# A change to a kernel

A Trainium2 kernel in raw Bass. Each change is traced through the code before it is run; then its result is given, and at the end why.

## The inputs

From the reference program:

~~~python
kernel_name = 'mk_dlrm_tower_d1_rec_b0c5f4'
~~~

The reference program's inputs, by name, type and shape:

~~~text
dense_ctx: float32 [1024, 16]
ids: int32 [1024, 5]
tbl_0: float32 [1000, 1024]
tbl_1: float32 [1000, 1024]
tbl_2: float32 [10000, 1024]
tbl_3: float32 [1000, 1024]
tbl_4: float32 [10000, 1024]
W_top1: float32 [4112, 512]
b_top1: float32 [512]
W_top2: float32 [512, 256]
b_top2: float32 [256]
W_top3: float32 [256, 1]
L0_rec_W0: float32 [10, 1024, 1024]
L0_rec_b0: float32 [10, 1024]
L0_rec_G0w: float32 [4, 1024, 4]
L0_rec_G0b: float32 [4, 4]
L0_rec_Gs0w: float32 [1024, 10]
L0_rec_Gs0b: float32 [10]
L0_rec_W1: float32 [10, 1024, 1024]
L0_rec_b1: float32 [10, 1024]
L0_rec_G1w: float32 [4, 1024, 4]
L0_rec_G1b: float32 [4, 4]
~~~

## The kernel

This version passes the check below. Parts that the changes do not touch are left out, as marked.

~~~python
from contextlib import ExitStack
import numpy as np
import concourse.bass as bass
from concourse import mybir
B, D, T, NE = 1024, 1024, 4, 10
P = 128
HALVES, N = 2, 512
KT = D // P
NBT = N // P
EXPERTS = (8, 9, 0, 1, 2, 3, 4, 5, 6, 7)
DENSE = 16
TOP1, TOP2 = 512, 256
MT1, MT2 = TOP1 // P, TOP2 // P
STEP = 2 * KT
NG = T
LOGIT_ROWS = 66
ONES_ROW = 32
U_SH0, U_T0, U_SH1, U_DENSE = 0, STEP, STEP * (T + 1), STEP * (T + 2)
U_T1 = U_DENSE + 2
U_T1N = U_T1 + STEP
HALF_UNITS = U_T1N + (T - 1) * (STEP + MT1) + MT1
EUNITS = 2 * STEP * (T + 1)
HALF_STEPS = 2 * (T + 1) + T
GATED = 2 * T + 1
PAIRS = 8 * (T + 1) + 8 * T
BCASTS = 2 + 6 * T + 4 * T
GATE_LOADS = 16 + 32 * 2 * T
DENSE_COLS = TOP1 // 2 + N
Q4 = 4
ROWSETS = 5 * NBT
RAW = 4
def build(nc, ids, dense_t, tbl_0, tbl_1, tbl_2, tbl_3, tbl_4, w0, w1, w_top, w_dense, w_top2, w_top3,
          b0, b1, b_top1, b_top2, gs_w, g_w, g_b, comb_s, comb_t, gs_b, ident_in, out):
    f32, f32r, i32 = mybir.dt.float32, mybir.dt.float32r, mybir.dt.int32
    ALU, ACT, AX = mybir.AluOpType, mybir.ActivationFunctionType, mybir.AxisListType
    tables = (tbl_0, tbl_1, tbl_2, tbl_3, tbl_4)
    ctx = ExitStack()
    with ctx:
        def sb(name, shape, dt=f32):
            return ctx.enter_context(nc.sbuf_tensor(name, shape, dt))
        def bank(name):
            return ctx.enter_context(nc.psum_tensor(name, [P, N], f32))
        def sem(name):
            return ctx.enter_context(nc.semaphore(name))
        slots = sb("slots", [P, 5 * KT, N])
        act_hi = sb("act_hi", [P, KT, N], f32r)
        act_lo = sb("act_lo", [P, KT, N], f32r)
        eo_sh = sb("eo_sh", [P, 2 * KT, N])
# ... lines 49 to 57 left out
        gate_t = gw[0:12, :, :].rearrange("p k n -> p (k n)")[:, 0:N]
        comb = sb("comb", [ONES_ROW + 1, NE + NG])
        comb_sh, comb_tk = comb[:, 0:NE], comb[:, NE:]
        lg = sb("lg", [P, NBT, NE])
        small = sb("small", [P, 2 * NBT + 2])
        mx, rs, warm = small[:, 0:NBT], small[:, NBT:2 * NBT], small[:, 2 * NBT:]
        gsh = sb("gsh", [P, NBT, NE])
        g6 = sb("g6", [P, NBT, 6])
        g12 = sb("g12", [P, NBT, LOGIT_ROWS], f32r)
        pick = sb("pick", [12, 6], f32r)
        ident = prod[:, 0, 0:P]
        ident_r = sb("ident_r", [P, P], f32r)
        idx = sb("idx", [P, ROWSETS * HALVES * Q4], i32)
        bias0 = sb("bias0", [P, NE * KT])
        bias1 = sb("bias1", [P, NE * KT])
        tower_c = sb("tower_c", [P, MT1 + 2 * MT2])
        bias_t1, bias_t2, w3 = tower_c[:, 0:MT1], tower_c[:, MT1:MT1 + MT2], tower_c[:, MT1 + MT2:]
        main = [bank(f"main{i}") for i in range(2)]
        gps = [bank(f"gps{i}") for i in range(2)]
        top = [bank(f"top{i}") for i in range(MT1)]
        consts_in = sem("consts_in")
        idx_in = sem("idx_in")
        raw_in = [sem(f"raw_in{i}") for i in range(RAW)]
        dctx_in = [sem(f"dctx_in{i}") for i in range(2)]
        gw_in = sem("gw_in")
        ident_rdy = sem("ident_rdy")
        x_in = [sem(f"x_in{i}") for i in range(2)]
        idx_rdy = sem("idx_rdy")
        y_out = sem("y_out")
        hi_split = sem("hi_split")
        lo_split = sem("lo_split")
        act_hi_rdy = sem("act_hi_rdy")
        act_lo_rdy = sem("act_lo_rdy")
        act_free = sem("act_free")
        unit_done = sem("unit_done")
        evac_done = sem("evac_done")
        x_done = sem("x_done")
        pair_done = sem("pair_done")
        sh_done = sem("sh_done")
        gw_rdy = sem("gw_rdy")
        gw_step = sem("gw_step")
# ... lines 99 to 108 left out
        chain = sem("chain")
        h1_rdy = sem("h1_rdy")
        t2_done = sem("t2_done")
        h2_rdy = sem("h2_rdy")
        y_done = sem("y_done")
        y_rdy = sem("y_rdy")
        pre_rdy = sem("pre_rdy")
        block = ctx.enter_context(nc.Block())
        def rows(g):
            return (4, g) if g < NBT else (g // NBT - 1, g % NBT)
        def stage(g):
            return eo_b[:, 2 * (g % 2):2 * (g % 2) + 2, :].rearrange("p a (s n) -> p (a s) n", s=2)
        def places(h):
            return h * HALF_UNITS, h * (HALF_UNITS + 2)
        def steps(h):
            return h * HALF_STEPS, h * (HALF_STEPS + 1)
        @block.sync
        def _(sp):
            def unit(src, i, slot, U, parts=P, cols=KT * P):
                if not isinstance(U, int) or U >= RAW:
                    sp.wait_ge(hi_split, U - RAW + 1)
                    sp.wait_ge(lo_split, U - RAW + 1)
                sp.dma_start(raw[0:parts, slot, 0:cols],
                             src[bass.ds(i, 1), 0:parts, :].rearrange("a p n -> p (a n)"))\
                    .then_inc(raw_in[slot], 16)
            def stream(src, first, count, U, off, start=0):
                with sp.Fori(start, count // RAW) as i:
                    for c in range(RAW):
                        unit(src, first + i * RAW + c, (off + c) % RAW, U + i * RAW + c)
            def gate_load(g, q):
                sp.wait_ge(gw_rdy, q)
                sp.wait_ge(lt_done, q)
                sp.dma_start(gw_raw[:, 0:KT * NG], g_w[bass.ds(g, 1), :, :].rearrange("a p n -> p (a n)"))\
                    .then_inc(gw_in, 16)
                sp.dma_start(comb_tk[ONES_ROW:ONES_ROW + 1, :], g_b[bass.ds(g, 1), :]).then_inc(gw_in, 16)
            def top2(h, U):
                for d in range(2):
                    unit(w_top2, d, (U + d) % RAW, U + d, cols=2 * TOP2)
            def gated_stream(src, first, U, off, g, q, start=0):
                stream(src, first, STEP // 2, U, off, start)
                gate_load(g, q)
                stream(src, first + STEP // 2, STEP // 2, U + STEP // 2, off)
            for q in range(Q4):
                sp.dma_start(idx[q * 32:(q + 1) * 32, :], ids).then_inc(idx_in, 16)
            sp.dma_start(ident, ident_in).then_inc(ident_rdy, 16)
            sp.dma_start(gw_raw[:, :], gs_w).then_inc(gw_in, 16)
            for h in range(HALVES):
                (first, base), gated = places(h), h * GATED
                if h == 0:
                    for c in range(RAW):
                        unit(w0, c, c, c)
                gated_stream(w0, 0, first, first % RAW, 0, gated + 1, start=1 if h == 0 else 0)
                if h:
                    top2(h - 1, first + STEP)
                with sp.Fori(0, T) as t:
                    gated_stream(w0, STEP + t * STEP, base + U_T0 + t * STEP, 0, t + 1, gated + 2 + t)
                stream(w1, 0, STEP, base + U_SH1, 0)
                for d in range(2):
                    slot = (U_DENSE + d) % RAW
                    unit(w_dense, d, slot, base + U_DENSE + d, parts=DENSE, cols=TOP1 // 2)
                    sp.dma_start(raw[0:DENSE, slot, TOP1 // 2:DENSE_COLS], dense_t[:, h * N:(h + 1) * N])\
                        .then_inc(dctx_in[d], 16)
                off = U_T1 % RAW
                gated_stream(w1, STEP, base + U_T1, off, T + 1, gated + T + 2)
                with sp.Fori(0, T - 2) as t:
                    gated_stream(w1, 2 * STEP + t * STEP, base + U_T1N + t * (STEP + MT1), off, T + 2 + t,
                                 gated + T + 3 + t)
                    stream(w_top, t * MT1, MT1, base + U_T1N + STEP + t * (STEP + MT1), off)
                late = base + U_T1N + (T - 2) * (STEP + MT1)
                stream(w1, STEP * T, STEP // 2, late, off)
                if h + 1 < HALVES:
                    sp.wait_ge(gw_rdy, gated + GATED)
                    sp.dma_start(gw_raw[:, :], gs_w).then_inc(gw_in, 16)
                stream(w1, STEP * T + STEP // 2, STEP // 2, late + STEP // 2, off)
                stream(w_top, (T - 2) * MT1, MT1, late + STEP, off)
                stream(w_top, (T - 1) * MT1, MT1, late + STEP + MT1, off)
            top2(HALVES - 1, late + STEP + 2 * MT1)
        @block.gpsimd
        def _(pool):
            pool.wait_ge(idx_rdy, Q4)
            for h in range(HALVES):
                if h:
                    pool.wait_ge(pair_done, h * PAIRS)
                for g in range(ROWSETS):
                    t, bt = rows(g)
                    if g >= 2:
                        pool.wait_ge(x_done, h * ROWSETS + g - 1)
                    for s in range(Q4):
                        c = ((t * HALVES + h) * NBT + bt) * Q4 + s
                        pool.indirect_dma_start(
                            stage(g)[:, s, :], None, tables[t].rearrange("v (q n) -> (v q) n", q=Q4),
                            bass.IndirectOffsetOnAxis(ap=idx[:, c:c + 1], axis=0)).then_inc(x_in[g % 2], 16)
        @block.tensor
        def _(pe):
            def three(dst, lhs_hi, lhs_lo, rhs_hi, rhs_lo, start, stop):
                nc.tensor.matmul(dst, lhs_hi, rhs_hi, start=start, stop=False)
                nc.tensor.matmul(dst, lhs_hi, rhs_lo, start=False, stop=False)
                return nc.tensor.matmul(dst, lhs_lo, rhs_hi, start=False, stop=stop)
            def unit(dst, slot, U, S=None, last=False, start=True, stop=True, between=None):
                pe.wait_ge(hi_split, U + 1)
                pe.wait_ge(lo_split, U + 1)
                for k in range(KT):
                    if S is not None:
                        pe.wait_ge(act_hi_rdy, S * KT + k + 1)
                        pe.wait_ge(act_lo_rdy, S * KT + k + 1)
                    w = slice(k * P, (k + 1) * P)
                    mm = three(dst[:, :], w_hi[:, slot, w], w_lo[:, slot, w], act_hi[:, k, :], act_lo[:, k, :],
                               start and k == 0, stop and k == KT - 1)
                    if k == KT - 1:
                        mm.then_inc(unit_done, 1)
                    elif last:
                        mm.then_inc(act_free, 1)
                    if between:
                        between(k)
            def expert(u, U, E, **more):
                if not isinstance(E, int) or E >= 2:
                    pe.wait_ge(evac_done, E - 1)
                unit(main[u % 2], u % 2, U, **more)
            def logits(Q):
                def emit(k):
                    if k == 0:
                        pe.wait_ge(gw_rdy, Q + 1)
                        if not isinstance(Q, int) or Q:
                            pe.wait_ge(gt_evac, Q)
                    nc.tensor.matmul(gps[0][0:LOGIT_ROWS, :], gw[:, k, :], act_hi[:, k, :],
                                     start=(k == 0), stop=False, skip_group_check=True)
                    mm = nc.tensor.matmul(gps[0][0:LOGIT_ROWS, :], gw[:, k, :], act_lo[:, k, :],
                                          start=False, stop=(k == KT - 1), skip_group_check=True)
                    if k == KT - 1:
                        mm.then_inc(logit_done, 1)
                return emit
            def turn_logits(Q, R, shared):
                adder, n = (comb_sh, NE) if shared else (comb_tk, NG)
                def emit(k):
                    if k != 3:
                        return
                    pe.wait_ge(logit_evac, Q + 1)
                    pe.wait_ge(gw_in, shared if shared else gate_row(Q))
                    if not isinstance(R, int) or R:
                        pe.wait_ge(gb_rdy, R)
                    for bt in range(NBT):
                        mm = nc.tensor.matmul(gps[1][:, bt * n:(bt + 1) * n],
                                              logit_t[:, bt * P:(bt + 1) * P], adder, start=True, stop=True)
                    mm.then_inc(lt_done, 1)
                return emit
            def gate_row(Q):
                return gate_in_base[0] + Q * 32
            gate_in_base = [0]
            def turn_gates(Q):
                pe.wait_ge(g12_rdy, Q + 1)
                for bt in range(NBT):
                    mm = nc.tensor.matmul(gps[0][0:LOGIT_ROWS, bt * P:(bt + 1) * P], g12[:, bt, :], ident_r[:, :],
                                          start=True, stop=True)
                mm.then_inc(gt_done, 1)
            def broadcast(Q, R, order, places):
                def emit(k):
                    for n in [i for i, at in enumerate(places) if at == k]:
                        if n == 0:
                            pe.wait_ge(gt_evac, Q + 1)
                        if n >= 2:
                            pe.wait_ge(gb_rdy, R + n - 1)
                        j = order[n]
                        nc.tensor.matmul(gps[1 - n % 2][:, :], pick[:, j:j + 1].broadcast_to([12, P]),
                                         gate_t, start=True, stop=True).then_inc(bc_done, 1)
                return emit
# ... lines 274 to 279 left out
                def third(k):
                    if k == 1:
                        turn_gates(Q)
                    bc(k)
# ... lines 284 to 291 left out
            def tower(U, S, stop=False):
                for m in range(MT1):
                    unit(top[m], m % 2, U + m, S=S if m == 0 else None, last=(m == MT1 - 1),
                         start=False, stop=stop)
            def tower2(h, U, S, banks):
                for d in range(2):
                    pe.wait_ge(hi_split, U + d + 1)
                    pe.wait_ge(lo_split, U + d + 1)
                    for c in range(2):
                        k = 2 * d + c
                        pe.wait_ge(act_hi_rdy, S * KT + 2 * (k + 1))
                        pe.wait_ge(act_lo_rdy, S * KT + 2 * (k + 1))
                        for m in range(MT2):
                            w = slice((c * MT2 + m) * P, (c * MT2 + m + 1) * P)
                            mm = three(banks[m][:, :], w_hi[:, d, w], w_lo[:, d, w], act_hi[:, k, :], act_lo[:, k, :],
                                       k == 0, k == MT1 - 1)
                            if k == MT1 - 1 and m == 0:
                                mm.then_inc(t2_done, 1)
                    mm.then_inc(unit_done, 1)
                for k in range(MT2):
                    pe.wait_ge(h2_rdy, h * MT2 + k + 1)
                    mm = nc.tensor.matmul(banks[2][0:1, :], w3[:, k:k + 1], eo_b[:, k, :],
                                          start=(k == 0), stop=(k == MT2 - 1))
                    if k == 0:
                        mm.then_inc(act_free, KT - 1)
                mm.then_inc(y_done, 1)
            pe.wait_ge(pre_rdy, 1)
            for h in range(HALVES):
                (first, u0), (sf, s0), e0, q0, r0 = places(h), steps(h), h * EUNITS, h * GATED, h * BCASTS
                gate_in_base[0] = h * GATE_LOADS + 16 - q0 * 32
                gated_step(first, e0, sf, q0, r0, [4, 5], shared=h * GATE_LOADS + 16)
                if h:
                    tower2(h - 1, first + STEP, s0, top)
                with pe.Fori(0, T) as t:
                    gated_step(u0 + U_T0 + t * STEP, e0 + STEP + t * STEP, s0 + 1 + t, q0 + 1 + t, r0 + 2 + t * 6,
                               [4, 0, 2, 3, 5, 1])
                u, e = u0 + U_SH1, e0 + (T + 1) * STEP
                expert(0, u, e, S=s0 + T + 1)
                expert(1, u + 1, e + 1)
                with pe.Fori(0, 6) as i:
# ... lines 332 to 335 left out
                if h:
                    pe.wait_ge(y_rdy, h)
                for d in range(2):
                    U = u0 + U_DENSE + d
                    pe.wait_ge(hi_split, U + 1)
                    pe.wait_ge(lo_split, U + 1)
                    for c in range(2):
                        w = slice(c * P, (c + 1) * P)
                        mm = three(top[2 * d + c][:, :], w_hi[0:DENSE, d, w], w_lo[0:DENSE, d, w],
                                   w_hi[0:DENSE, d, TOP1 // 2:DENSE_COLS], w_lo[0:DENSE, d, TOP1 // 2:DENSE_COLS], True, False)
                    mm.then_inc(unit_done, 1)
                own = [0, 2, 3, 1]
                e, s, q, r = e + STEP, s0 + T + 2, q0 + T + 1, r0 + 2 + 6 * T
# ... lines 349 to 357 left out
                tower(u + STEP + MT1, s + 2, stop=True)
            pe.wait_ge(evac_done, HALVES * EUNITS)
            tower2(HALVES - 1, u + STEP + 2 * MT1, s + 3, main + gps)
        @block.scalar
        def _(act):
            def split_hi(slot, rawslot, turn, parts=P, cols=KT * P):
                act.wait_ge(raw_in[rawslot], turn * 16 + 16)
                nc.scalar.activation(w_hi[0:parts, slot, 0:cols], raw[0:parts, rawslot, 0:cols], ACT.Copy)\
                    .then_inc(hi_split, 1)
            def evacuate(src, dst, bias):
                nc.scalar.activation(dst, src, ACT.Relu, bias=bias).then_inc(evac_done, 1)
            def hand_over(S, chunk, ks, U):
                for k in ks:
                    if not isinstance(S, int) or S:
                        if k < KT - 1:
                            act.wait_ge(act_free, (S - 1) * (KT - 1) + k + 1)
                        else:
                            act.wait_ge(unit_done, U)
                    nc.scalar.activation(act_hi[:, bass.ds(k, 1), :], slots[:, bass.ds(chunk + k, 1), :],
                                         ACT.Copy).then_inc(act_hi_rdy, 1)
            def gate_copies(R, first, last, order, Pb):
                for n in range(first, last):
                    act.wait_ge(bc_done, R + n + 1)
                    if n == first > 0:
                        act.wait_ge(pair_done, Pb)
                    nc.scalar.activation(gate_b[:, order[n], :], gps[1 - n % 2][:, :], ACT.Copy).then_inc(gb_rdy, 1)
            def gate_slot(j, Q, R, rows_, order, Pb):
# ... lines 385 to 393 left out
                if j == 2:
                    act.wait_ge(gt_done, Q + 1)
                    if not isinstance(R, int) or R:
                        act.wait_ge(bc_done, R)
                    nc.scalar.activation(gate_t, gps[0][0:12, :], ACT.Copy).then_inc(gt_evac, 1)
                    if not isinstance(Pb, int) or Pb > 8:
                        act.wait_ge(pair_done, Pb - 4)
                    gate_copies(R, 0, n, order, Pb)
                if j == 3:
                    gate_copies(R, n, len(order), order, Pb)
            def step(U, V, off, dest, bias, gates=None):
                for j in range(1, STEP - 1):
                    if j == 1 and gates:
                        gate_slot(0, *gates)
                    act.wait_ge(unit_done, U + j)
                    split_hi((j + 1) % 2, (off + j + 1) % RAW, V + (off + j + 1) // RAW)
                    dest_wait(dest, j - 1)
                    evacuate(main[(j - 1) % 2][:, :], dest(j - 1), bias(j - 1))
                    if gates:
                        gate_slot(j, *gates)
            def dest_wait(dest, u):
                if u in dest.waits:
                    for s_, v in dest.waits[u]:
                        act.wait_ge(s_, v)
            def shared_dest(waits):
                def dest(u):
                    return eo_sh[:, u, :]
                dest.waits = waits
                return dest
            def task_dest(t, S, Pb):
                def dest(u):
                    if u < KT:
                        return slots[:, bass.ds(t * KT + u, 1), :]
                    return eo_b[:, bass.ds(u % 4, 1), :]
                dest.waits = {
                    0: [(act_lo_rdy, (S + 1) * KT)],
                    KT: [(pair_done, Pb)],
                    KT + 4: [(pair_done, Pb + 5)],
                    KT + 6: [(pair_done, Pb + 6)],
                }
                return dest
            def biases(tile, first):
                return lambda u: tile[:, bass.ds(first + u, 1)]
            def change(U, V, off, dest, bias, S, chunk, shared=None):
                act.wait_ge(unit_done, U - 1)
                split_hi(0, off % RAW, V)
# ... lines 440 to 447 left out
                act.wait_ge(unit_done, U)
                dest_wait(dest, STEP - 1)
                evacuate(main[1][:, :], dest(STEP - 1), bias(STEP - 1))
                split_hi(1, (off + 1) % RAW, V + (off + 1) // RAW)
                if shared:
                    act.wait_ge(sh_done, shared + 3)
                    hand_over(S, chunk, (6, 7), U)
            def first_step_out(h, U, dest, bias, S):
                V, off = U // RAW, U % RAW
                act.wait_ge(unit_done, U - 1)
                split_hi(0, off, V)
                evacuate(main[0][:, :], dest(STEP - 2), bias(STEP - 2))
                act.wait_ge(x_done, (h + 1) * ROWSETS)
                if h == 0:
                    hand_over(S, 0, range(KT), U)
                else:
                    first_outputs(h - 1, S - 1, top)
                act.wait_ge(unit_done, U)
                split_hi(1, off + 1, V)
                evacuate(main[1][:, :], dest(STEP - 1), bias(STEP - 1))
                if h == 0:
                    return
                V, off = (U + 2) // RAW, (U + 2) % RAW
                act.wait_ge(unit_done, U + 1)
                split_hi(0, off, V)
                second_outputs(h - 1, U, top)
                split_hi(1, off + 1, V)
                for k in range(KT):
                    nc.scalar.activation(act_hi[:, k, :], slots[:, k, :], ACT.Copy).then_inc(act_hi_rdy, 1)
                result(h - 1, top)
            def first_sums(h):
                act.wait_ge(pair_done, (h + 1) * PAIRS)
                for m in range(MT1):
                    act.wait_ge(unit_done, places(h + 1)[0] + (2 if h else 0) - MT1 + m + 1)
                    nc.scalar.activation(gate_b[:, m, :], top[m][:, :], ACT.Relu, bias=bias_t1[:, m:m + 1])\
                        .then_inc(h1_rdy, 1)
            def first_outputs(h, S, banks):
                for k in range(MT1):
                    act.wait_ge(h1_rdy, h * MT1 + k + 1)
                    act.wait_ge(act_free, (S - 1) * (KT - 1) + k + 1)
                    nc.scalar.activation(act_hi[:, k, :], gate_b[:, k, :], ACT.Copy).then_inc(act_hi_rdy, 2)
            def second_outputs(h, U, banks):
                for m in range(MT2):
                    if m == 0:
                        act.wait_ge(t2_done, h + 1)
                    else:
                        act.wait_ge(unit_done, U + 2)
                    nc.scalar.activation(eo_b[:, m, :], banks[m][:, :], ACT.Relu, bias=bias_t2[:, m:m + 1])\
                        .then_inc(h2_rdy, 1)
            def result(h, banks):
                act.wait_ge(y_done, h + 1)
                act.wait_ge(lt_done, (h + 1) * GATED + (h + 1 < HALVES))
                nc.scalar.activation(logit_t[0:1, :], banks[2][0:1, :], ACT.Copy).then_inc(y_rdy, 1)
                act.wait_ge(y_rdy, h + 1)
                act.dma_start(out[h:h + 1, :], logit_t[0:1, :]).then_inc(y_out, 16)
                act.wait_ge(y_out, 16 * (h + 1))
            def tower_slots(U, V, off, S, chunk, needs=None, last=False):
                for j in (1, 2):
                    act.wait_ge(unit_done, U + j)
                    split_hi((j + 1) % 2, (off + j + 1) % RAW, V + (off + j + 1) // RAW)
                act.wait_ge(unit_done, U + 3)
                split_hi(0, off, V + 1)
                if last:
                    return
                if needs:
                    act.wait_ge(*needs)
                hand_over(S, chunk, range(KT), U + 4)
                act.wait_ge(unit_done, U + 4)
                split_hi(1, (off + 1) % RAW, V + 1 + (off + 1) // RAW)
            for dst, src in ((bias0, b0), (bias1, b1), (bias_t1, b_top1), (bias_t2, b_top2), (w3, w_top3)):
                act.dma_start(dst[:, :], src).then_inc(consts_in, 16)
            act.dma_start(comb_sh[0:ONES_ROW, :], comb_s).then_inc(consts_in, 16)
            act.dma_start(comb_sh[ONES_ROW:ONES_ROW + 1, :], gs_b).then_inc(consts_in, 16)
            act.dma_start(comb_tk[0:ONES_ROW, :], comb_t).then_inc(consts_in, 16)
            act.wait_ge(chain, 4)
            nc.scalar.activation(warm[:, 1:2], warm[:, 0:1], ACT.Exp)
            split_hi(0, 0, 0)
            split_hi(1, 1, 0)
            act.wait_ge(x_done, NBT)
            hand_over(0, 4 * KT, range(KT), 0)
            act.wait_ge(pre_rdy, 1)
            act.wait_ge(consts_in, 16 * 8)
            for h in range(HALVES):
                (first, u0), (sf, s0), q0, r0, p0 = places(h), steps(h), h * GATED, h * BCASTS, h * PAIRS
                v0 = u0 // RAW
                dest, bias = shared_dest({0: [(pair_done, p0)]} if h else {}), biases(bias0, 0)
                step(first, first // RAW, first % RAW, dest, bias, (q0, r0, 2 * NE, [4, 5], p0))
                first_step_out(h, first + STEP, dest, bias, s0 + 1)
                def task0(t, shared=None):
                    U, V = u0 + U_T0 + t * STEP, (u0 + U_T0) // RAW + t * (STEP // RAW)
                    S, Pb = s0 + 1 + t, p0 + 8 + t * 8
                    dest, bias = task_dest(t, S, Pb), biases(bias0, STEP + t * STEP)
                    step(U, V, 0, dest, bias, (q0 + 1 + t, r0 + 2 + t * 6, 2 * NG, [4, 0, 2, 3, 5, 1], Pb))
                    change(U + STEP, V + STEP // RAW, 0, dest, bias, S + 1, (t + 1) * KT, shared=shared)
# ... lines 542 to 544 left out
                U, S = u0 + U_SH1, s0 + T + 1
                V = U // RAW
# ... lines 547 to 570 left out
                def task1(n, last=False):
                    t, Sn, Pn, Ut, Vt = n + 1, S + 1 + n * 2, Pb + 8 + n * 8, Un + n * both, Vn + n * (both // RAW)
                    dest, bias = task_dest(t, Sn, Pn), biases(bias1, STEP + t * STEP)
                    step(Ut, Vt, off, dest, bias, (Q + 1 + n, R + 4 + n * 4, 2 * NG, own, Pn))
                    change(Ut + STEP, Vt + STEP // RAW, off, dest, bias, Sn + 1, (t - 1) * KT)
                    tower_slots(Ut + STEP, Vt + STEP // RAW, off, Sn + 2, (t if last else t + 1) * KT,
                                needs=(pair_done, Pn + 8) if last else None)
                with act.Fori(0, T - 2) as n:
                    task1(n)
                task1(T - 2, last=True)
                U = Un + (T - 1) * both
                if h + 1 < HALVES:
                    tower_slots(U, U // RAW, off, steps(h + 1)[0], 4 * KT,
                                needs=(x_done, (h + 1) * ROWSETS + NBT))
                    first_sums(h)
            tower_slots(U, U // RAW, off, None, None, last=True)
            first_sums(HALVES - 1)
            S, U = s0 + HALF_STEPS, U + MT1
            first_outputs(HALVES - 1, S, main + gps)
            act.wait_ge(unit_done, U)
            split_hi(1, (off + 1) % RAW, U // RAW + (off + 1) // RAW)
            second_outputs(HALVES - 1, U, main + gps)
            result(HALVES - 1, main + gps)
        @block.vector
        def _(dve):
            class Count:
                start, n = 0, 0
            links = Count()
            def link(ins):
                links.n += 1
                ins.then_inc(chain, 1)
                return links.start + links.n
            def after(value):
                dve.wait_ge(chain, value)
            def split_lo(U, slot, rawslot, turn, parts=P, cols=KT * P):
                dve.wait_ge(raw_in[rawslot], turn * 16 + 16)
                dve.wait_ge(hi_split, U + 1)
                nc.vector.tensor_tensor(w_lo[0:parts, slot, 0:cols], raw[0:parts, rawslot, 0:cols],
                                        w_hi[0:parts, slot, 0:cols], ALU.subtract).then_inc(lo_split, 1)
            def hand_over(S, chunk, ks):
                for k in ks:
                    dve.wait_ge(act_hi_rdy, S * KT + k + 1)
                    nc.vector.tensor_tensor(act_lo[:, bass.ds(k, 1), :], slots[:, bass.ds(chunk + k, 1), :],
                                            act_hi[:, bass.ds(k, 1), :], ALU.subtract).then_inc(act_lo_rdy, 1)
            def split_gates(q_in, Q, n, R):
                dve.wait_ge(gw_in, q_in)
                if not isinstance(Q, int) or Q:
                    dve.wait_ge(logit_done, Q)
                    dve.wait_ge(gb_rdy, R)
                src = gw_raw[:, 0:KT * n].rearrange("p (k n) -> p k n", k=KT)
                nc.vector.tensor_copy(gw[:, :, 0:n], src).then_inc(gw_step, 1)
                dve.wait_ge(gw_step, Q + 1)
                nc.vector.tensor_tensor(gw[:, :, n:2 * n], src, gw[:, :, 0:n], ALU.subtract).then_inc(gw_rdy, 1)
            def softmax(Q, n, shared_at=None):
                t = slice(0, n)
                dve.wait_ge(lt_done, Q + 1)
                ps = gps[1][:, 0:NBT * n].rearrange("p (b n) -> p b n", b=NBT)
                after(link(nc.vector.tensor_reduce(mx[:, :], ps, AX.X, ALU.max)))
                nc.vector.tensor_tensor(lg[:, :, t], ps, mx[:, :, None].broadcast_to([P, NBT, n]),
                                        ALU.subtract).then_inc(shift_rdy, 1)
                dve.wait_ge(exp_rdy, Q + 1)
                after(link(nc.vector.tensor_reduce(mx[:, :], lg[:, :, t], AX.X, ALU.add)))
                after(link(nc.vector.reciprocal(rs[:, :], mx[:, :])))
# ... lines 634 to 645 left out
            def gate(j):
                return gate_b[:, j:j + 1, :].broadcast_to([P, 2, N])
            def gating(kind, t, E, R, Pb, shb=None):
# ... lines 649 to 651 left out
                def pair(first, p):
                    return slots[:, bass.ds(first * KT + 2 * p, 2), :]
                def sh(x, p):
                    return eo_sh[:, x * KT + 2 * p:x * KT + 2 * p + 2, :]
                def out_of_psum(u):
                    dve.wait_ge(evac_done, E + u + 2)
                def mul(dst, src, j, name, needs):
                    dve.wait_ge(gb_rdy, R + order.index(j) + 1)
                    for n in needs:
                        wait(n)
                    seen[name] = (chain, link(nc.vector.tensor_tensor(dst, src, gate(j), ALU.mult)))
                def add(dst, x, needs, name, signal=None):
                    for n in needs:
                        wait(n)
                    ins = nc.vector.tensor_tensor(dst, dst, x, ALU.add)
                    if signal is None:
                        signal = (chain, link(ins))
                    else:
                        ins.then_inc(signal[0], 1)
                    seen[name] = signal
                def wait(name):
                    if name in seen:
                        dve.wait_ge(*seen[name])
                if not isinstance(Pb, int) or Pb:
                    seen["tmp read"] = (pair_done, Pb)
                def a_ops(p):
                    done = (pair_done, Pb + p + 1)
                    if kind == "shared":
                        def first():
                            out_of_psum(2 * p)
                            dve.wait_ge(gb_rdy, R + 1)
                            nc.vector.tensor_tensor(pair(4, p), sh(0, p), gate(4), ALU.mult).then_inc(pair_done, 1)
                        return [first]
                    a = pair(t, p)
# ... lines 686 to 702 left out
                def b_ops(p):
                    done = (pair_done, Pb + 5 + p)
                    def gated_first(then):
                        dve.wait_ge(pair_done, Pb + p + 1)
                        then()
                    if kind == "shared":
                        return [lambda: (out_of_psum(KT + 2 * p), mul(tmp, sh(1, p), 5, "sh", ["tmp read"])),
                                lambda: gated_first(lambda: add(pair(4, p), tmp, ["sh"], "tmp read", done))]
                    b = eo_b[:, 2 * (p % 2):2 * (p % 2) + 2, :]
                    own = lambda: gated_first(lambda: add(pair(t, p), b, ["own"], "own done", done))
                    if kind == "layer1":
                        return [lambda: (out_of_psum(KT + 2 * p), mul(b, b, 1, "own", [])), own]
                    return [lambda: (out_of_psum(KT + 2 * p), mul(tmp, b, 5, "sh", ["tmp read"])),
                            lambda: add(pair(4, p), tmp, ["sh"], "tmp read", (sh_done, shb + p + 1)),
                            lambda: mul(b, b, 1, "own", ["sh"]), own]
                return a_ops, b_ops
            def transpose_rows(h, g):
                t, bt = rows(g)
                before = h * (ROWSETS // 2) + g // 2
                dve.wait_ge(x_in[g % 2], 16 * Q4 * (before + 1))
                for s in range(Q4):
                    at = bt * P + s * 32
                    ins = nc.vector.transpose(slots[:, t * KT:(t + 1) * KT, at:at + 32], stage(g)[:, s, :])
                ins.then_inc(x_done, 1)
            def run(ops):
                for op in ops:
                    op()
            def step(U, V, off, ops=None, gates=None, split=None, plan=None, late=(), x=None):
                sets = iter(range(NBT, ROWSETS))
                queue = []
                if plan:
                    for p in range(4):
# ... lines 735 to 756 left out
            def change(U, V, off, S, chunk, ops, shared=False):
                split_lo(U, 0, off, V)
                b2, b3 = ops[1](2), ops[1](3)
                if shared:
                    hand_over(S, chunk, range(0, 6))
                    run(b3[:2])
                    hand_over(S, chunk, (6, 7))
                    split_lo(U + 1, 1, off + 1, V)
                    return b2[2:] + b3[2:]
                hand_over(S, chunk, range(KT))
                split_lo(U + 1, 1, off + 1, V)
                run(b2 + b3)
            def tower_slots(U, V, off, S, chunk, last=False, x=None):
                for j in (1, 2):
                    split_lo(U + j + 1, (j + 1) % 2, (off + j + 1) % RAW, V + (off + j + 1) // RAW)
                    if x is not None:
                        transpose_rows(x, 2 * j - 2)
                        transpose_rows(x, 2 * j - 1)
                split_lo(U + 4, 0, off, V + 1)
                if not last:
                    hand_over(S, chunk, range(KT))
                    split_lo(U + 5, 1, (off + 1) % RAW, V + 1 + (off + 1) // RAW)
            def first_outputs(S):
                for k in range(MT1):
                    dve.wait_ge(act_hi_rdy, S * KT + 2 * (k + 1))
                    nc.vector.tensor_tensor(act_lo[:, k, :], gate_b[:, k, :], act_hi[:, k, :], ALU.subtract)\
                        .then_inc(act_lo_rdy, 2)
            def loop_links(i, per):
                begun = links.start + links.n
                links.start, links.n = begun + i * per, 0
                return begun
            def end_links(begun, turns, per):
                assert links.n == per, (links.n, per)
                links.start, links.n = begun + turns * per, 0
            nc.vector.memset(gw[:, :, :].bitcast(f32), 0.0).then_inc(chain, 1)
            nc.vector.memset(logit_t[:, :], 1.0).then_inc(chain, 1)
            nc.vector.memset(g6[:, :, :], 0.0).then_inc(chain, 1)
            nc.vector.memset(warm[:, :], 0.0).then_inc(chain, 1)
            nc.vector.memset(g12[:, :, :].bitcast(f32), 0.0).then_inc(chain, 1)
            links.n = 5
            after(5)
            dve.wait_ge(idx_in, 16 * Q4)
            for q in range(Q4):
                part = idx[q * 32:(q + 1) * 32, :]
                nc.vector.tensor_scalar(part, part, float(Q4), float(q), ALU.mult, ALU.add).then_inc(idx_rdy, 1)
            dve.wait_ge(ident_rdy, 16)
            after(link(nc.vector.tensor_tensor(pick[:, :], prod[0:12, 0, 0:6], prod[0:12, 0, 6:12], ALU.add)))
            nc.vector.tensor_copy(ident_r[:, :], ident).then_inc(pre_rdy, 1)
            dve.wait_ge(pre_rdy, 1)
            split_gates(16, 0, NE, 0)
            split_lo(0, 0, 0, 0)
            split_lo(1, 1, 1, 0)
            for g in range(NBT):
                transpose_rows(0, g)
            hand_over(0, 4 * KT, range(KT))
            plan0 = [3, 3, 3, 3, 4, 3, 3, 3, 4, 3, 2, 2]
            plan0_last = plan0[:10] + [3, 3]
            for h in range(HALVES):
                (first, u0), (sf, s0), e0, q0, r0, p0 = \
                    places(h), steps(h), h * EUNITS, h * GATED, h * BCASTS, h * PAIRS
                gin = h * GATE_LOADS + 16
                ops = gating("shared", 4, e0, r0, p0)
                step(first, first // RAW, first % RAW, ops, (q0, NE), (gin + 32, q0 + 1, NG, r0 + 2), x=h)
                U = first + STEP
                if h == 0:
                    change(U, U // RAW, U % RAW, s0 + 1, 0, ops)
                else:
# ... lines 824 to 828 left out
                def task0(t, plan, last=False):
                    U, V = u0 + U_T0 + t * STEP, (u0 + U_T0) // RAW + t * (STEP // RAW)
                    ops = gating("layer0", t, e0 + STEP + t * STEP, r0 + 2 + t * 6, p0 + 8 + t * 8,
                                 h * 4 * T + t * 4)
                    step(U, V, 0, ops, (q0 + 1 + t, NG, t * 2), (gin + 64 + t * 32, q0 + 2 + t, NG, r0 + 8 + t * 6),
                         plan)
                    return change(U + STEP, V + STEP // RAW, 0, s0 + 2 + t, (t + 1) * KT, ops, shared=last)
# ... lines 836 to 840 left out
                U = u0 + U_SH1
                step(U, U // RAW, 0, late=left)
                D0, U, off = u0 + U_DENSE, u0 + U_T1, U_T1 % RAW
                V, S = U // RAW, s0 + T + 2
                dve.wait_ge(dctx_in[0], 16 * (h + 1))
                split_lo(D0, 0, 0, D0 // RAW, parts=DENSE, cols=DENSE_COLS)
                hand_over(S, 0, range(KT))
                dve.wait_ge(dctx_in[1], 16 * (h + 1))
                split_lo(D0 + 1, 1, 1, D0 // RAW, parts=DENSE, cols=DENSE_COLS)
                split_lo(U, 0, off, V)
# ... lines 851 to 857 left out
                def task1(n, split, last=False):
                    t, Sn, Ut, Vt = n + 1, S + 1 + n * 2, Un + n * both, Vn + n * (both // RAW)
                    ops = gating("layer1", t, E + STEP + n * STEP, R + 4 + n * 4, Pb + 8 + n * 8)
                    step(Ut, Vt, off, ops, (Q + 1 + n, NG), split)
                    change(Ut + STEP, Vt + STEP // RAW, off, Sn + 1, (t - 1) * KT, ops)
                    tower_slots(Ut + STEP, Vt + STEP // RAW, off, Sn + 2, (t if last else t + 1) * KT)
# ... lines 864 to 870 left out
                U = Un + (T - 1) * both
# ... lines 872 to 879 left out
def _quarters(w):
    e, _, n = w.shape
    return w.reshape(e, Q4, KT, 32, n).transpose(0, 2, 1, 3, 4).reshape(e, D, n)
def _units(w, strips):
    e, k, _ = w.shape
    return np.ascontiguousarray(
        w.reshape(e, k // P, P, strips, P).transpose(0, 3, 2, 1, 4).reshape(e * strips, P, k))
def kernel(dense_ctx, ids, tbl_0, tbl_1, tbl_2, tbl_3, tbl_4, W_top1, b_top1, W_top2, b_top2, W_top3,
# ... lines 888 to 890 left out
    from concourse.bass_utils import run_bass_kernel_spmd as run
    a = {k: np.asarray(v) for k, v in locals().items() if k not in ("bacc", "run")}
    order = list(EXPERTS)
    def kt_cols(w):
        k, n = w.shape
        return np.ascontiguousarray(w.reshape(k // P, P, n).transpose(1, 0, 2).reshape(P, -1))
    def per_part(v):
        return np.ascontiguousarray(v.reshape(-1, P).T)
    def combine(n):
        c = np.zeros((ONES_ROW, n), np.float32)
        c[np.arange(2 * n), np.arange(2 * n) % n] = 1.0
        return c
    w_top1 = a["W_top1"]
    laid = {
        "ids": np.ascontiguousarray(a["ids"].T.reshape(ROWSETS * HALVES * Q4, 32).T),
        "dense_t": np.ascontiguousarray(a["dense_ctx"].T),
        "tbl_0": a["tbl_0"], "tbl_1": a["tbl_1"], "tbl_2": a["tbl_2"], "tbl_3": a["tbl_3"], "tbl_4": a["tbl_4"],
        "w0": _units(_quarters(a["L0_rec_W0"][order]), KT),
        "w1": _units(a["L0_rec_W1"][order], KT),
        "w_top": _units(w_top1[:T * D].reshape(T, D, TOP1), MT1),
        "w_dense": np.ascontiguousarray(w_top1[T * D:].reshape(DENSE, 2, TOP1 // 2).transpose(1, 0, 2)),
        "w_top2": np.ascontiguousarray(
            a["W_top2"].reshape(2, 2, P, TOP2).transpose(0, 2, 1, 3).reshape(2, P, 2 * TOP2)),
        "w_top3": per_part(a["W_top3"]),
        "b0": per_part(a["L0_rec_b0"][order]), "b1": per_part(a["L0_rec_b1"][order]),
        "b_top1": per_part(a["b_top1"]), "b_top2": per_part(a["b_top2"]),
        "gs_w": kt_cols(_quarters(a["L0_rec_Gs0w"][None])[0]),
# ... lines 918 to 924 left out
    args = {n: nc.dram_tensor(f"in_{n}", v.shape, mybir.dt.from_np(v.dtype), kind="ExternalInput").ap()
            for n, v in laid.items()}
    y = nc.dram_tensor("y", (HALVES, N), mybir.dt.float32, kind="ExternalOutput").ap()
# ... lines 928 to 931 left out
~~~

## The check

Each version is built for the chip and then run in the instruction-level simulator with its race detector on. The run must end, and the outputs must be finite and agree with the reference within bounds. A version can fail by a data race, a semaphore race, a deadlock, NaN or inf, wrong values, a read of memory that it has not written, or a refusal by the build. The simulator fills memory that was never written with NaN and refuses most reads of bytes that still belong to an earlier tile.

## Change 1, to the kernel above

~~~diff
--- before.py
+++ after.py
@@ -28,6 +28,7 @@
 DENSE_COLS = TOP1 // 2 + N
 Q4 = 4
 ROWSETS = 5 * NBT
+IDX = NBT + (ROWSETS * HALVES - NBT) * Q4
 RAW = 4
 def build(nc, ids, dense_t, tbl_0, tbl_1, tbl_2, tbl_3, tbl_4, w0, w1, w_top, w_dense, w_top2, w_top3,
           b0, b1, b_top1, b_top2, gs_w, g_w, g_b, comb_s, comb_t, gs_b, ident_in, out):
@@ -67,7 +68,7 @@
         pick = sb("pick", [12, 6], f32r)
         ident = prod[:, 0, 0:P]
         ident_r = sb("ident_r", [P, P], f32r)
-        idx = sb("idx", [P, ROWSETS * HALVES * Q4], i32)
+        idx = sb("idx", [P, IDX], i32)
         bias0 = sb("bias0", [P, NE * KT])
         bias1 = sb("bias1", [P, NE * KT])
         tower_c = sb("tower_c", [P, MT1 + 2 * MT2])
@@ -83,6 +84,10 @@
         ident_rdy = sem("ident_rdy")
         x_in = [sem(f"x_in{i}") for i in range(2)]
         idx_rdy = sem("idx_rdy")
+        x0_in = [sem(f"x0_in{i}") for i in range(NBT)]
+        x0_even = sem("x0_even")
+        x0_odd = sem("x0_odd")
+        x0_turned = sem("x0_turned")
         y_out = sem("y_out")
         hi_split = sem("hi_split")
         lo_split = sem("lo_split")
@@ -118,6 +123,14 @@
             return (4, g) if g < NBT else (g // NBT - 1, g % NBT)
         def stage(g):
             return eo_b[:, 2 * (g % 2):2 * (g % 2) + 2, :].rearrange("p a (s n) -> p (a s) n", s=2)
+        def set_no(h, g):
+            return h * ROWSETS + g - NBT
+        whole = [eo_sh[:, 2 * i:2 * i + 2, :].rearrange("p a n -> p (a n)") for i in range(NBT)]
+        ordered = [eo_sh[:, KT + 2 * i:KT + 2 * i + 2, :].rearrange("p a n -> p (a n)") for i in range(NBT)]
+        def by_order(i):
+            return (ordered[i].rearrange("p (k q c) -> p k q c", k=KT, q=Q4),
+                    whole[i].rearrange("p (q k c) -> p k q c", q=Q4, k=KT))
+        x0_bank = [main[0], gps[0], main[1], gps[1]] + top
         def places(h):
             return h * HALF_UNITS, h * (HALF_UNITS + 2)
         def steps(h):
@@ -148,8 +161,7 @@
                 stream(src, first, STEP // 2, U, off, start)
                 gate_load(g, q)
                 stream(src, first + STEP // 2, STEP // 2, U + STEP // 2, off)
-            for q in range(Q4):
-                sp.dma_start(idx[q * 32:(q + 1) * 32, :], ids).then_inc(idx_in, 16)
+            sp.dma_start(idx[:, :], ids).then_inc(idx_in, 16)
             sp.dma_start(ident, ident_in).then_inc(ident_rdy, 16)
             sp.dma_start(gw_raw[:, :], gs_w).then_inc(gw_in, 16)
             for h in range(HALVES):
@@ -185,16 +197,20 @@
             top2(HALVES - 1, late + STEP + 2 * MT1)
         @block.gpsimd
         def _(pool):
+            pool.wait_ge(idx_in, 16)
+            for bt in range(NBT):
+                pool.indirect_dma_start(whole[bt], None, tbl_4, bass.IndirectOffsetOnAxis(ap=idx[:, bt:bt + 1], axis=0))\
+                    .then_inc(x0_in[bt], 16)
             pool.wait_ge(idx_rdy, Q4)
             for h in range(HALVES):
                 if h:
                     pool.wait_ge(pair_done, h * PAIRS)
-                for g in range(ROWSETS):
+                for g in range(0 if h else NBT, ROWSETS):
                     t, bt = rows(g)
-                    if g >= 2:
-                        pool.wait_ge(x_done, h * ROWSETS + g - 1)
+                    if set_no(h, g) >= 2 and g >= 2:
+                        pool.wait_ge(x_done, set_no(h, g) - 1)
                     for s in range(Q4):
-                        c = ((t * HALVES + h) * NBT + bt) * Q4 + s
+                        c = NBT + ((t * HALVES + (h if t < T else 0)) * NBT + bt) * Q4 + s
                         pool.indirect_dma_start(
                             stage(g)[:, s, :], None, tables[t].rearrange("v (q n) -> (v q) n", q=Q4),
                             bass.IndirectOffsetOnAxis(ap=idx[:, c:c + 1], axis=0)).then_inc(x_in[g % 2], 16)
@@ -315,7 +331,16 @@
                     if k == 0:
                         mm.then_inc(act_free, KT - 1)
                 mm.then_inc(y_done, 1)
+            pe.wait_ge(ident_rdy, 16)
+            for bt in range(NBT):
+                pe.wait_ge(x0_odd if bt % 2 else x0_even, bt // 2 + 1)
+                for k in range(KT):
+                    mm = nc.tensor.transpose(x0_bank[k][:, bt * P:(bt + 1) * P], ordered[bt][:, k * P:(k + 1) * P], ident)
+                    if bt == NBT - 1:
+                        mm.then_inc(x0_turned, 1)
             pe.wait_ge(pre_rdy, 1)
+            pe.wait_ge(act_hi_rdy, 2)
+            pe.wait_ge(act_lo_rdy, 2)
             for h in range(HALVES):
                 (first, u0), (sf, s0), e0, q0, r0 = places(h), steps(h), h * EUNITS, h * GATED, h * BCASTS
                 gate_in_base[0] = h * GATE_LOADS + 16 - q0 * 32
@@ -457,7 +482,7 @@
                 act.wait_ge(unit_done, U - 1)
                 split_hi(0, off, V)
                 evacuate(main[0][:, :], dest(STEP - 2), bias(STEP - 2))
-                act.wait_ge(x_done, (h + 1) * ROWSETS)
+                act.wait_ge(x_done, set_no(h, ROWSETS))
                 if h == 0:
                     hand_over(S, 0, range(KT), U)
                 else:
@@ -522,9 +547,13 @@
             act.wait_ge(chain, 4)
             nc.scalar.activation(warm[:, 1:2], warm[:, 0:1], ACT.Exp)
             split_hi(0, 0, 0)
+            for i in (1, 3):
+                act.wait_ge(x0_in[i], 16)
+                nc.scalar.activation(*by_order(i), ACT.Copy).then_inc(x0_odd, 1)
             split_hi(1, 1, 0)
-            act.wait_ge(x_done, NBT)
-            hand_over(0, 4 * KT, range(KT), 0)
+            for k in range(KT):
+                act.wait_ge(x0_turned, k + 1)
+                nc.scalar.activation(act_hi[:, k, :], x0_bank[k][:, :], ACT.Copy).then_inc(act_hi_rdy, 1)
             act.wait_ge(pre_rdy, 1)
             act.wait_ge(consts_in, 16 * 8)
             for h in range(HALVES):
@@ -581,7 +610,7 @@
                 U = Un + (T - 1) * both
                 if h + 1 < HALVES:
                     tower_slots(U, U // RAW, off, steps(h + 1)[0], 4 * KT,
-                                needs=(x_done, (h + 1) * ROWSETS + NBT))
+                                needs=(x_done, set_no(h + 1, NBT)))
                     first_sums(h)
             tower_slots(U, U // RAW, off, None, None, last=True)
             first_sums(HALVES - 1)
@@ -718,8 +747,7 @@
                 return a_ops, b_ops
             def transpose_rows(h, g):
                 t, bt = rows(g)
-                before = h * (ROWSETS // 2) + g // 2
-                dve.wait_ge(x_in[g % 2], 16 * Q4 * (before + 1))
+                dve.wait_ge(x_in[g % 2], 16 * Q4 * (set_no(h, g) // 2 + 1))
                 for s in range(Q4):
                     at = bt * P + s * 32
                     ins = nc.vector.transpose(slots[:, t * KT:(t + 1) * KT, at:at + 32], stage(g)[:, s, :])
@@ -795,20 +823,26 @@
             nc.vector.memset(g12[:, :, :].bitcast(f32), 0.0).then_inc(chain, 1)
             links.n = 5
             after(5)
-            dve.wait_ge(idx_in, 16 * Q4)
+            dve.wait_ge(idx_in, 16)
             for q in range(Q4):
-                part = idx[q * 32:(q + 1) * 32, :]
+                part = idx[q * 32:(q + 1) * 32, NBT:]
                 nc.vector.tensor_scalar(part, part, float(Q4), float(q), ALU.mult, ALU.add).then_inc(idx_rdy, 1)
+            def put_in_order(i):
+                dve.wait_ge(x0_in[i], 16)
+                nc.vector.tensor_copy(*by_order(i)).then_inc(x0_even, 1)
+            put_in_order(0)
             dve.wait_ge(ident_rdy, 16)
             after(link(nc.vector.tensor_tensor(pick[:, :], prod[0:12, 0, 0:6], prod[0:12, 0, 6:12], ALU.add)))
             nc.vector.tensor_copy(ident_r[:, :], ident).then_inc(pre_rdy, 1)
             dve.wait_ge(pre_rdy, 1)
+            put_in_order(2)
             split_gates(16, 0, NE, 0)
             split_lo(0, 0, 0, 0)
             split_lo(1, 1, 1, 0)
-            for g in range(NBT):
-                transpose_rows(0, g)
-            hand_over(0, 4 * KT, range(KT))
+            for k in range(KT):
+                dve.wait_ge(act_hi_rdy, k + 1)
+                nc.vector.tensor_tensor(act_lo[:, k, :], x0_bank[k][:, :], act_hi[:, k, :], ALU.subtract)\
+                    .then_inc(act_lo_rdy, 1)
             plan0 = [3, 3, 3, 3, 4, 3, 3, 3, 4, 3, 2, 2]
             plan0_last = plan0[:10] + [3, 3]
             for h in range(HALVES):
@@ -900,9 +934,11 @@
         c = np.zeros((ONES_ROW, n), np.float32)
         c[np.arange(2 * n), np.arange(2 * n) % n] = 1.0
         return c
+    by_table = a["ids"].T
+    quarter_ids = np.concatenate([by_table[:T].reshape(-1, 32), by_table[T, N:].reshape(-1, 32)]).T
     w_top1 = a["W_top1"]
     laid = {
-        "ids": np.ascontiguousarray(a["ids"].T.reshape(ROWSETS * HALVES * Q4, 32).T),
+        "ids": np.concatenate([by_table[T, :N].reshape(NBT, P).T, np.tile(quarter_ids, (Q4, 1))], axis=1),
         "dense_t": np.ascontiguousarray(a["dense_ctx"].T),
         "tbl_0": a["tbl_0"], "tbl_1": a["tbl_1"], "tbl_2": a["tbl_2"], "tbl_3": a["tbl_3"], "tbl_4": a["tbl_4"],
         "w0": _units(_quarters(a["L0_rec_W0"][order]), KT),
~~~

### Trace

1. Hunks in order.
 - Constant `IDX = NBT + (ROWSETS * HALVES - NBT) * Q4` and the `idx` tile width.
 - Seven new semaphores: `x0_in[0..3]`, `x0_even`, `x0_odd`, `x0_turned`.
 - Helpers `set_no`, `whole`, `ordered`, `by_order` (views of `eo_sh`), and `x0_bank` (all eight PSUM banks).
 - sync: one DMA fills `idx`, so `idx_in` reaches 16.
 - gpsimd: four whole-row gathers from `tbl_4`; the quarter gathers of half 0 start at g=4; new wait values and column `c`.
 - tensor: 32 transposes into `x0_bank`, then waits for 2 on `act_hi_rdy` and `act_lo_rdy`.
 - scalar: `x_done` values; two reorder copies; `act_hi` filled from PSUM.
 - vector: `x_in` values; `idx_in` 16; the scaling skips columns 0..3; two reorder copies; `act_lo` filled from PSUM.
 - host: new layout of `ids`.

2. Index layout. IDX = 4 + (40 - 4)*4 = 148. On the host, `by_table[T, :N].reshape(NBT, P).T` is [128, 4]. `by_table[:T].reshape(-1, 32)` has 128 rows and `by_table[T, N:]` gives 16, so the transpose is [32, 144], tiled to [128, 144]. The concatenation is [128, 148], which matches `idx`. Column for t=2, h=1, bt=3, s=1: 4 + ((4+1)*4+3)*4+1 = 4+93; row 93 of the 32-wide list is 2*32 + 16 + 12 + 1 = 93. For t=4, h=1, bt=0: 4+128, the first of the 16 rows. The last, bt=3, s=3, is 147. Closed.

3. Does the scaling spoil the whole-row ids? `part = idx[q * 32:(q + 1) * 32, NBT:]` leaves columns 0..3 as raw ids, and `tbl_4` is gathered unrearranged, so raw ids are right. The gather reads column bt while VectorE rewrites columns 4 and up; the bytes are disjoint. Both sides wait for `idx_in` 16, the full count of the single DMA. The quarter gathers still wait for `idx_rdy` 4. Closed.

4. Feature order. The old path put feature q*256 + k*32 + c on partition q*32 + c of chunk k, which is what `_quarters` gives the weights. The new copy is `ordered[p,(k q c)] = whole[p,(q k c)]`; `by_order` returns (destination, source), the argument order of both `tensor_copy` and `activation`. A transpose of `ordered[bt][:, k*P:(k+1)*P]` puts q*32 + c on the partition and the batch row on column bt*128 + p. The gathered id for partition p of column bt is row bt*128 + p. Same layout. Each view has three free dims behind the partition, of equal sizes 8, 4, 32, and every later dim steps inside the partition's own row. Closed.

5. Who writes and reads `eo_sh`? `whole[i]` is chunks 2i, 2i+1 (0..7); `ordered[i]` is 8+2i, 9+2i (8..15). There is no overlap, so no copy overlaps its own source. Each gather has its own `x0_in[bt]`, waited at 16 before the copy. The copies signal: VectorE does 0 and 2 on `x0_even`, ScalarE does 1 and 3 on `x0_odd`. The PE waits for even≥1, odd≥1, even≥2, odd≥2 for bt=0..3. Each counter has one in-order producer, so no wait can be met by the wrong increment. Closed.

6. Can the first evacuation into `eo_sh` overtake these reads? The first `shared_dest` has no waits in half 0. ScalarE's `step` begins with `act.wait_ge(unit_done, U + j)` at j=1. That increment sits on unit 0's last matmul, issued after all 32 transposes, and the Trainium skill's TensorE page says matmuls complete in program order. The VectorE reads of `whole` precede `x0_even`, which the PE awaited. Closed by `unit_done`.

7. Transposes as operands. `ordered` and `ident` are f32 in SBUF, and the output is an f32 [128,128] slice of a PSUM bank. Four column slices of 512 bytes fill one 2 KiB bank. A later transpose into the bank may clear its written bits, but the PSUM page of the Trainium skill states that only bits are cleared and data stays; nothing accumulates here. `ident` is a view of `prod`, filled by the DMA on `ident_rdy`, and the PE waits for 16. Is `prod` overwritten early? Its other allocation lines are left out; the printed gating writes into `tmp` need `evac_done`, hence PE units after the transposes. Closed as far as printed.

8. PSUM sharing. On bt=3 the transpose for k increments `x0_turned`; ScalarE waits k+1 and reads bank k while the PE writes k+1 or later. VectorE reads bank k after `act_hi_rdy` ≥ k+1, so ScalarE has left it. VectorE's subtract has one PSUM input, and the other is SBUF. No two engines meet in a bank.

9. When does the PE return to those banks? `x0_bank[0]` = main[0] and `[1]` = gps[0]; the waits for 2 on `act_hi_rdy` and `act_lo_rdy` cover both before unit 0 and the logits. gps[1] is `x0_bank[3]`: `turn_logits` acts at k == 3. `gated_step` is partly left out, so which unit carries it is unseen. If it were unit 0 with S=0, the PE would already have waited for 4 on both counters; in a later unit it has waited for 8. main[1] (k=2) is first written by unit 1, after unit 0 awaited 8 of each. The top banks come far later. Closed.

10. Counters replaced. The removed `hand_over` calls gave eight `act_hi_rdy` and eight `act_lo_rdy`; the new loops give eight each, so S=1 starts at 8 as before. The removed transposes gave four `x_done`: half 0 now ends at 16 = set_no(0,20), half 1's first four reach 20 = set_no(1,4), and the end is 36 = set_no(1,20). Each waiting line uses these values.

11. `x_in`: g=4 has set_no 0 and waits 64 on `x_in[0]`; g=19 has set_no 15, waiting 8*64 on `x_in[1]`; half 1's g=0 is set 16, waiting 9*64. Eight sets of each parity ran in half 0. Closed.

12. Stage reuse. g=6 has set_no 2 and waits x_done≥1, meaning set 4 is turned; g=7 waits 2. In half 1, g=0,1 skip the wait but `pair_done` ≥ PAIRS stands ahead; g=2 has set_no 18 and waits 17, the turn of half 1's g=0. Closed. VectorE's `step` is partly left out, but its visible `sets = iter(range(NBT, ROWSETS))` names the same 16 sets.

13. Does any reader miss `slots[:, 4*KT:]` in half 0? The shared `a_ops` writes `pair(4, p)` whole from `sh(0, p)` before `b_ops` adds to it. The old reader `hand_over(0, 4 * KT, ...)` is gone on both engines. Closed.

14. Could the prologue deadlock? VectorE reaches `put_in_order(0)` after `chain` 5 and the scaling, then `ident_rdy`, then `put_in_order(2)`; none needs ScalarE or the PE. ScalarE needs raw loads 0 and 1, `x0_in[1]` and `x0_in[3]`, all without circular waits. The gathers need only `idx_in`. The transposes then run, ScalarE fills `act_hi`, VectorE finishes `split_lo` (both `hi_split` increments precede the PSUM copies) and fills `act_lo`. No cycle.

15. Space: `idx` shrinks from 160 to 148 columns and no other tile is added; seven semaphores are added to several dozen.

16. Weighing: no fault appears in the printed lines. The riskiest new access is the reuse of main and gps banks by the first units after the x0 reads; it closes with `pe.wait_ge(act_lo_rdy, 2)` and unit 0's per-k waits. Remaining doubt lies in left-out lines and builder rules for the fp32 transpose and the three-dim copies. The forecast is a pass.

Verdict before the run: it passes the check (chance of passing: 88 in 100).

### Result

The version passed the check.

## Why change 1 passed

A near version deadlocked:

~~~text
DeadlockException: Deadlock detected!
simulate(): machine quiescent with 13 timeline(s) still parked — deadlock:
  Core 0: ACT waits for DVE, DVE waits for ACT.
  The program has branches, so an instruction said to be still to come may never run.
  Core 0: ACT is stuck at I-6649 (EventSemaphore, just before kernel.py:401): x_done (Sem128) is 16 and must be >= 20. DVE I-11704 (StreamTranspose, kernel.py:753) would add 1, but comes 779 instructions after I-9959, where DVE is stuck; 19 more instructions would add to it.
[cut]
~~~

From that version to this one:

~~~diff
--- before.py
+++ after.py
@@ -483,5 +483,5 @@
                 split_hi(0, off, V)
                 evacuate(main[0][:, :], dest(STEP - 2), bias(STEP - 2))
-                act.wait_ge(x_done, (h + 1) * ROWSETS)
+                act.wait_ge(x_done, set_no(h, ROWSETS))
                 if h == 0:
                     hand_over(S, 0, range(KT), U)
~~~

The deciding rule comes from the code: a wait may ask only for as many increments as can happen before it. Half 0 used to turn 20 row sets. The change fetches the first four whole and transposes them on the PE, so their `transpose_rows` calls, and four increments of `x_done`, are gone. Half 0 now ends at 16, the first four sets of half 1 bring 20, and the end is 36.

`act.wait_ge(x_done, set_no(h, ROWSETS))` in `first_step_out` asks for 16 at h=0 and 36 at h=1.

The near version kept `(h + 1) * ROWSETS`, which is 20 at h=0. The message shows exactly that: `x_done` is 16 and must be >= 20. The StreamTranspose plus 19 further adders are the 20 increments still to come, so the total is 36. Those transposes come after the point where DVE is parked.

ACT stands before its `hand_over(S, 0, range(KT), U)`. DVE is therefore likely parked in its own `hand_over`, at `dve.wait_ge(act_hi_rdy, S * KT + k + 1)`; the cut message does not name that semaphore. At h=1 the old value, 40, would exceed 36 as well (not run).

On a chip. No chip run of this version is shown, and a pass in the simulator leaves that open.

The trace in hindsight. The forecast was right. Step 10 decided it: it recounted `x_done` as 16, 20 and 36 and matched the waits, which is where the near version broke; the message's 16 plus 1 plus 19 agrees. Step 16 ranked the PSUM reuse as riskiest, yet the near fault was in the counter. Step 6 is loose where it says that ScalarE's `step` begins with the `unit_done` wait: `gate_slot(0, *gates)` runs before it at j=1, and the evacuation still follows that wait. Steps 6, 9, 12 and 13 leaned partly on left-out lines of `gate_slot`, `gated_step`, `step` and `a_ops`, and step 7 on the unseen allocation of `prod`. The result settles, for the checker, the doubts about the fp32 transposes and the reordering copies.

To carry over. When a change takes some producers out of a counted semaphore, recompute every absolute wait on it, on every engine and in each half, from the increments that remain before that wait.
